# First hand-synchronised version of the whole two-layer ViT tower: tokeniser, both attention blocks, the gated FFN and the expert FFN

A Trainium2 kernel in raw Bass, reviewed for correctness before it was run.

## The reference

~~~python
import numpy as np
import jax
import jax.numpy as jnp
def _softmax(x, axis=-1):
    return jax.nn.softmax(x, axis=axis)
def _gelu(x):
    return jax.nn.gelu(x, approximate=True)
def _silu(x):
    return jax.nn.silu(x)
def _sigmoid(x):
    return jax.nn.sigmoid(x)
def _layernorm(x, axis=-1, eps=1e-05):
    m = jnp.mean(x, axis=axis, keepdims=True)
    v = jnp.var(x, axis=axis, keepdims=True)
    return (x - m) / jnp.sqrt(v + eps)
def _scatter_add(tgt, idx, src, axis=0):
    return tgt.at[idx].add(src)
def _segment_sum(src, seg, n):
    return jax.ops.segment_sum(src, seg, n)
kernel_name = 'mk_vit_tower_d2_tok_img256_r4_5aeefe'
def setup_inputs(seed: int=0):
    np.random.seed(seed)
    _w = jnp.asarray
    def _rec_inputs():
        import jax
        import jax.numpy as jnp
        _rk = jax.random.key(seed)
        x = -0.0003702 + 0.999946 * jax.random.normal(jax.random.fold_in(_rk, 1), (128, 1, 84, 84), jnp.float32)
        return x
    x = _rec_inputs()
    def _L0_tok_setup():
        import jax, jax.numpy as jnp
        import numpy as np
        PH, PW = (64, 25)
        SH, SW = (64, 12)
        def _unfold(x, ph, pw, sh, sw):
            B, C, H, W = x.shape
            nh = (H - ph) // sh + 1
            nw = (W - pw) // sw + 1
            rows = jnp.arange(nh)[:, None] * sh + jnp.arange(ph)[None, :]
            cols = jnp.arange(nw)[:, None] * sw + jnp.arange(pw)[None, :]
            p = x[:, :, rows, :]
            p = p[:, :, :, :, cols]
            p = jnp.transpose(p, (0, 2, 4, 1, 3, 5))
            return p.reshape(B, nh * nw, C * ph * pw)
        key = jax.random.key(seed)
        kx, kw = jax.random.split(key, 2)
        x = jax.random.normal(kx, (64, 1, 64, 1000), dtype=jnp.float32)
        in_dim = 1 * PH * PW
        weight = jax.random.normal(kw, (in_dim, 64), dtype=jnp.float32) / np.sqrt(in_dim).astype(np.float32)
        bias = jnp.zeros((64,), dtype=jnp.float32)
        return {'x': x, 'weight': weight, 'bias': bias}
    _L0_tok_all = _L0_tok_setup()
    _L0_tok_in = {k: v for k, v in _L0_tok_all.items() if k in ('weight', 'bias')}
    del _L0_tok_all
    def _L0_attn_setup():
        import jax, jax.numpy as jnp
        import numpy as np
        B, N, D = (8, 512, 64)
        key = jax.random.key(seed)
        k1, k2, k3, k4 = jax.random.split(key, 4)
        s = D ** (-0.5)
        return {'x': jax.random.normal(k1, (B, N, D), dtype=jnp.float32), 'Wq': jax.random.normal(k2, (D, D), dtype=jnp.float32) * s, 'Wk': jax.random.normal(k3, (D, D), dtype=jnp.float32) * s, 'Wv': jax.random.normal(k4, (D, D), dtype=jnp.float32) * s}
    _L0_attn_all = _L0_attn_setup()
    _L0_attn_in = {k: v for k, v in _L0_attn_all.items() if k in ('Wq', 'Wk', 'Wv')}
    del _L0_attn_all
    def _L0_ffn_setup():
        import jax, jax.numpy as jnp
        import numpy as np
        B, S, H, NH, NE = (4, 256, 64, 4, 4)
        D = H // NH
        EPS = 1e-08
        def layernorm(x, g, b):
            m = jnp.mean(x, axis=-1, keepdims=True)
            v = jnp.mean((x - m) ** 2, axis=-1, keepdims=True)
            return (x - m) / jnp.sqrt(v + EPS) * g + b
        key = jax.random.key(seed)
        ks = jax.random.split(key, 18)
        sc = 0.05
        return {'x': jax.random.normal(ks[0], (B, S, H), jnp.float32), 'hl_w': jax.random.normal(ks[1], (NH, D, H), jnp.float32) * sc, 'hl_b': jax.random.normal(ks[2], (NH, D), jnp.float32) * sc, 'wq': jax.random.normal(ks[3], (NH, NE, D, D), jnp.float32) * sc, 'wk': jax.random.normal(ks[4], (NH, D, D), jnp.float32) * sc, 'wv': jax.random.normal(ks[5], (NH, D, D), jnp.float32) * sc, 'gate_w': jax.random.normal(ks[6], (NH, NE, NE * D), jnp.float32) * sc, 'gate_b': jax.random.normal(ks[7], (NH, NE), jnp.float32) * sc, 'ln_g': jnp.ones((D,), jnp.float32), 'ln_b': jnp.zeros((D,), jnp.float32), 'fc1_w': jax.random.normal(ks[8], (D, D), jnp.float32) * sc, 'fc1_b': jax.random.normal(ks[9], (D,), jnp.float32) * sc, 'fc2_w': jax.random.normal(ks[10], (D, D), jnp.float32) * sc, 'fc2_b': jax.random.normal(ks[11], (D,), jnp.float32) * sc, 'fnorm_g': jnp.ones((D,), jnp.float32), 'fnorm_b': jnp.zeros((D,), jnp.float32), 'fgate_w': jax.random.normal(ks[12], (NH, H), jnp.float32) * sc}
    _L0_ffn_all = _L0_ffn_setup()
    _L0_ffn_in = {k: v for k, v in _L0_ffn_all.items() if k in ('hl_w', 'hl_b', 'wq', 'wk', 'wv', 'gate_w', 'gate_b', 'ln_g', 'ln_b', 'fc1_w', 'fc1_b', 'fc2_w', 'fc2_b', 'fnorm_g', 'fnorm_b', 'fgate_w')}
    del _L0_ffn_all
    def _L1_attn_setup():
        import jax, jax.numpy as jnp
        import numpy as np
        EMBED_DIM = 64
        B, S = (4, 2048)
        key = jax.random.key(seed)
        ks = jax.random.split(key, 9)
        d = EMBED_DIM
        s = 1.0 / np.sqrt(d)
        return {'x': jax.random.normal(ks[0], (B, S, d), dtype=jnp.float32), 'Wq': jax.random.uniform(ks[1], (d, d), jnp.float32, -s, s), 'bq': jax.random.uniform(ks[2], (d,), jnp.float32, -s, s), 'Wk': jax.random.uniform(ks[3], (d, d), jnp.float32, -s, s), 'bk': jax.random.uniform(ks[4], (d,), jnp.float32, -s, s), 'Wv': jax.random.uniform(ks[5], (d, d), jnp.float32, -s, s), 'bv': jax.random.uniform(ks[6], (d,), jnp.float32, -s, s), 'Wo': jax.random.uniform(ks[7], (d, d), jnp.float32, -s, s), 'bo': jax.random.uniform(ks[8], (d,), jnp.float32, -s, s)}
    _L1_attn_all = _L1_attn_setup()
    _L1_attn_in = {k: v for k, v in _L1_attn_all.items() if k in ('Wq', 'bq', 'Wk', 'bk', 'Wv', 'bv', 'Wo', 'bo')}
    del _L1_attn_all
    def _L1_ffn_setup():
        import jax, jax.numpy as jnp
        import numpy as np
        C = 64
        HID = 256
        E = 8
        TEMP = 1.0
        key = jax.random.key(seed)
        ks = jax.random.split(key, 7)
        x = jax.random.normal(ks[0], (8, 4096, C), dtype=jnp.float32)
        W1 = jax.random.normal(ks[1], (C, HID), dtype=jnp.float32) * 0.02
        b1 = jnp.zeros((HID,), dtype=jnp.float32)
        Wg = jax.random.normal(ks[2], (HID, E), dtype=jnp.float32) * 0.02
        bg = jnp.zeros((E,), dtype=jnp.float32)
        Wd = jax.random.normal(ks[3], (E, HID, C), dtype=jnp.float32) * 0.02
        bd = jnp.zeros((E, C), dtype=jnp.float32)
        return {'x': x, 'W1': W1, 'b1': b1, 'Wg': Wg, 'bg': bg, 'Wd': Wd, 'bd': bd}
    _L1_ffn_all = _L1_ffn_setup()
    _L1_ffn_in = {k: v for k, v in _L1_ffn_all.items() if k in ('W1', 'b1', 'Wg', 'bg', 'Wd', 'bd')}
    del _L1_ffn_all
    return {'x': x, 'L0_tok_weight': _L0_tok_in['weight'], 'L0_tok_bias': _L0_tok_in['bias'], 'L0_attn_Wq': _L0_attn_in['Wq'], 'L0_attn_Wk': _L0_attn_in['Wk'], 'L0_attn_Wv': _L0_attn_in['Wv'], 'L0_ffn_hl_w': _L0_ffn_in['hl_w'], 'L0_ffn_hl_b': _L0_ffn_in['hl_b'], 'L0_ffn_wq': _L0_ffn_in['wq'], 'L0_ffn_wk': _L0_ffn_in['wk'], 'L0_ffn_wv': _L0_ffn_in['wv'], 'L0_ffn_gate_w': _L0_ffn_in['gate_w'], 'L0_ffn_gate_b': _L0_ffn_in['gate_b'], 'L0_ffn_ln_g': _L0_ffn_in['ln_g'], 'L0_ffn_ln_b': _L0_ffn_in['ln_b'], 'L0_ffn_fc1_w': _L0_ffn_in['fc1_w'], 'L0_ffn_fc1_b': _L0_ffn_in['fc1_b'], 'L0_ffn_fc2_w': _L0_ffn_in['fc2_w'], 'L0_ffn_fc2_b': _L0_ffn_in['fc2_b'], 'L0_ffn_fnorm_g': _L0_ffn_in['fnorm_g'], 'L0_ffn_fnorm_b': _L0_ffn_in['fnorm_b'], 'L0_ffn_fgate_w': _L0_ffn_in['fgate_w'], 'L1_attn_Wq': _L1_attn_in['Wq'], 'L1_attn_bq': _L1_attn_in['bq'], 'L1_attn_Wk': _L1_attn_in['Wk'], 'L1_attn_bk': _L1_attn_in['bk'], 'L1_attn_Wv': _L1_attn_in['Wv'], 'L1_attn_bv': _L1_attn_in['bv'], 'L1_attn_Wo': _L1_attn_in['Wo'], 'L1_attn_bo': _L1_attn_in['bo'], 'L1_ffn_W1': _L1_ffn_in['W1'], 'L1_ffn_b1': _L1_ffn_in['b1'], 'L1_ffn_Wg': _L1_ffn_in['Wg'], 'L1_ffn_bg': _L1_ffn_in['bg'], 'L1_ffn_Wd': _L1_ffn_in['Wd'], 'L1_ffn_bd': _L1_ffn_in['bd']}
def reference(x, L0_tok_weight, L0_tok_bias, L0_attn_Wq, L0_attn_Wk, L0_attn_Wv, L0_ffn_hl_w, L0_ffn_hl_b, L0_ffn_wq, L0_ffn_wk, L0_ffn_wv, L0_ffn_gate_w, L0_ffn_gate_b, L0_ffn_ln_g, L0_ffn_ln_b, L0_ffn_fc1_w, L0_ffn_fc1_b, L0_ffn_fc2_w, L0_ffn_fc2_b, L0_ffn_fnorm_g, L0_ffn_fnorm_b, L0_ffn_fgate_w, L1_attn_Wq, L1_attn_bq, L1_attn_Wk, L1_attn_bk, L1_attn_Wv, L1_attn_bv, L1_attn_Wo, L1_attn_bo, L1_ffn_W1, L1_ffn_b1, L1_ffn_Wg, L1_ffn_bg, L1_ffn_Wd, L1_ffn_bd):
    import jax
    import jax.numpy as jnp
    def _L0_tok_ref(x, weight, bias):
        import jax, jax.numpy as jnp
        import numpy as np
        PH, PW = (64, 25)
        SH, SW = (64, 12)
        def _unfold(x, ph, pw, sh, sw):
            B, C, H, W = x.shape
            nh = (H - ph) // sh + 1
            nw = (W - pw) // sw + 1
            rows = jnp.arange(nh)[:, None] * sh + jnp.arange(ph)[None, :]
            cols = jnp.arange(nw)[:, None] * sw + jnp.arange(pw)[None, :]
            p = x[:, :, rows, :]
            p = p[:, :, :, :, cols]
            p = jnp.transpose(p, (0, 2, 4, 1, 3, 5))
            return p.reshape(B, nh * nw, C * ph * pw)
        p = _unfold(x, PH, PW, SH, SW)
        return jax.nn.gelu(jnp.einsum('bnk,kd->bnd', p, weight) + bias, approximate=False)
    def _L0_attn_ref(x, Wq, Wk, Wv):
        import jax, jax.numpy as jnp
        import numpy as np
        B, N, D = (8, 512, 64)
        q = jnp.einsum('bnd,ed->bne', x, Wq)
        k = jnp.einsum('bnd,ed->bne', x, Wk)
        v = jnp.einsum('bnd,ed->bne', x, Wv)
        energy = jnp.einsum('bqd,bkd->bqk', q, k)
        scaling = jnp.asarray(x.shape[-1] ** (-0.5), x.dtype)
        att = jax.nn.softmax(energy, axis=-1) * scaling
        out = jnp.einsum('bqk,bkv->bqv', att, v)
        return out
    def _L0_ffn_ref(x, hl_w, hl_b, wq, wk, wv, gate_w, gate_b, ln_g, ln_b, fc1_w, fc1_b, fc2_w, fc2_b, fnorm_g, fnorm_b, fgate_w):
        import jax, jax.numpy as jnp
        import numpy as np
        B, S, H, NH, NE = (4, 256, 64, 4, 4)
        D = H // NH
        EPS = 1e-08
        def layernorm(x, g, b):
            m = jnp.mean(x, axis=-1, keepdims=True)
            v = jnp.mean((x - m) ** 2, axis=-1, keepdims=True)
            return (x - m) / jnp.sqrt(v + EPS) * g + b
        b, s, h = x.shape
        nh, d, _ = wk.shape
        ne = wq.shape[1]
        sx = jnp.einsum('bsh,ndh->bnsd', x, hl_w) + hl_b[None, :, None, :]
        pad = sx == 0
        q = jnp.einsum('bnsd,neod->bneso', sx, wq)
        k = jnp.einsum('bnsd,nod->bnso', sx, wk)
        v = jnp.einsum('bnsd,nod->bnso', sx, wv)
        causal = jnp.where(jnp.tril(jnp.ones((s, s), bool)), 0.0, -jnp.inf).astype(x.dtype)
        scores = jnp.einsum('bnesd,bntd->bnest', q, k) * d ** 0.5 + causal
        att = jax.nn.softmax(scores, axis=-1)
        qkv = jnp.einsum('bnest,bntd->bnesd', att, v)
        qkv = jnp.where(pad[:, :, None], 0.0, qkv)
        out = jnp.transpose(qkv, (0, 1, 3, 2, 4)).reshape(b, nh, s, ne * d)
        gs = jax.nn.softmax(jnp.einsum('bnsf,nef->bnse', out, gate_w) + gate_b[None, :, None, :], axis=-1)
        mixed = jnp.einsum('bnsed,bnse->bnsd', out.reshape(b, nh, s, ne, d), gs)
        resid = sx[jnp.arange(nh), jnp.arange(nh)]
        hn = layernorm(mixed + resid, ln_g, ln_b)
        f_n = jnp.transpose(hn, (0, 2, 1, 3)).reshape(b, s, h)
        fx = f_n.reshape(b, s, nh, d)
        pm = fx == 0
        hx = jnp.where(pm, 0.0, fx @ fc1_w.T + fc1_b)
        hx = jax.nn.relu(hx)
        hx = jnp.where(pm, 0.0, hx @ fc2_w.T + fc2_b)
        hx = layernorm(hx + fx, fnorm_g, fnorm_b)
        fout = hx.reshape(b, s, h)
        fg = jax.nn.softmax(fout @ fgate_w.T, axis=-1)
        return (fout.reshape(b, s, nh, d) * fg[..., None]).reshape(b, s, h)
    def _L1_attn_ref(x, Wq, bq, Wk, bk, Wv, bv, Wo, bo):
        import jax, jax.numpy as jnp
        import numpy as np
        EMBED_DIM = 64
        B, S = (4, 2048)
        d = x.shape[-1]
        scaling = d ** (-0.5)
        q = x @ Wq.T + bq
        k = x @ Wk.T + bk
        v = x @ Wv.T + bv
        scores = jnp.einsum('bsd,btd->bst', q, k) * scaling
        weights = jax.nn.softmax(scores, axis=-1)
        attn = jnp.einsum('bst,btd->bsd', weights, v)
        return attn @ Wo.T + bo
    def _L1_ffn_ref(x, W1, b1, Wg, bg, Wd, bd):
        import jax, jax.numpy as jnp
        import numpy as np
        C = 64
        HID = 256
        E = 8
        TEMP = 1.0
        orig_shape = x.shape
        xf = x.reshape(-1, orig_shape[-1])
        H = jax.nn.gelu(xf @ W1 + b1, approximate=False)
        probs = jax.nn.softmax((H @ Wg + bg) / TEMP, axis=-1)
        assign = jnp.argmax(probs, axis=-1)
        out = jnp.zeros_like(xf)
        for e in range(Wd.shape[0]):
            y = H @ Wd[e] + bd[e]
            sel = (assign == e)[:, None]
            out = out + jnp.where(sel, probs[:, e:e + 1] * y, 0.0)
        return out.reshape(orig_shape)
    h = _L0_tok_ref(x, L0_tok_weight, L0_tok_bias)
    h = h + _L0_attn_ref(_layernorm(h, axis=-1), L0_attn_Wq, L0_attn_Wk, L0_attn_Wv)
    h = h + _L0_ffn_ref(_layernorm(h, axis=-1), L0_ffn_hl_w, L0_ffn_hl_b, L0_ffn_wq, L0_ffn_wk, L0_ffn_wv, L0_ffn_gate_w, L0_ffn_gate_b, L0_ffn_ln_g, L0_ffn_ln_b, L0_ffn_fc1_w, L0_ffn_fc1_b, L0_ffn_fc2_w, L0_ffn_fc2_b, L0_ffn_fnorm_g, L0_ffn_fnorm_b, L0_ffn_fgate_w)
    h = h + _L1_attn_ref(_layernorm(h, axis=-1), L1_attn_Wq, L1_attn_bq, L1_attn_Wk, L1_attn_bk, L1_attn_Wv, L1_attn_bv, L1_attn_Wo, L1_attn_bo)
    h = h + _L1_ffn_ref(_layernorm(h, axis=-1), L1_ffn_W1, L1_ffn_b1, L1_ffn_Wg, L1_ffn_bg, L1_ffn_Wd, L1_ffn_bd)
    return h
_drawn_inputs = setup_inputs
def setup_inputs(seed=0):
    import zlib
    import numpy as np
    out = dict(_drawn_inputs(seed))
    spreads = {'L0_tok_bias': (0.0, 0.1),
     'L0_ffn_ln_g': (1.0, 0.2),
     'L0_ffn_ln_b': (0.0, 0.1),
     'L0_ffn_fnorm_g': (1.0, 0.2),
     'L0_ffn_fnorm_b': (0.0, 0.1),
     'L1_ffn_b1': (0.0, 0.61),
     'L1_ffn_bg': (0.0, 0.347),
     'L1_ffn_bd': (0.0, 0.401)}
    factors = {'L0_ffn_wq': 8.0,
     'L0_ffn_wk': 8.0,
     'L0_ffn_gate_w': 32.154,
     'L0_ffn_gate_b': 22.578,
     'L0_ffn_fc1_w': 4.679,
     'L0_ffn_fc1_b': 8.0,
     'L0_ffn_fc2_w': 3.914,
     'L1_attn_bq': 7.997,
     'L1_attn_bk': 64.0,
     'L1_ffn_W1': 3.65,
     'L1_ffn_Wg': 3.935,
     'L1_ffn_Wd': 8.0}
    for name, (base, spread) in spreads.items():
        noise = np.random.default_rng([zlib.crc32(name.encode()), seed]).standard_normal(out[name].shape)
        drawn = base * np.exp(spread * noise) if base else spread * noise
        out[name] = jnp.asarray(drawn.astype(out[name].dtype))
    for name, factor in factors.items():
        out[name] = (out[name] * factor).astype(out[name].dtype)
    return out
~~~

## The kernel

A first version; none has passed the check yet.

The kernel runs the full tower on one core with batch on the 128 partitions and five tokens along the free axis, so all activations stay in SBUF. The tokeniser is a chain of accumulating matmuls over column pairs that starts as soon as each slice of the image arrives. Query/key and value/output weights are folded together on the chip beforehand, and biases ride in a 65th row. Engines are ordered by explicit semaphores, and `link` makes dependent instructions on one engine wait for each other.

~~~python
import concourse.bass as bass
from concourse import mybir
from contextlib import ExitStack
B, S, D = 128, 5, 64
PH, PW, SW = 64, 25, 12
PAIRS = (SW * (S - 1) + PW + 1) // 2
STEPS = SW // 2
NH, DH, NE = 4, 16, 4
HID, E = 256, 8
KC = HID // 128
EPS, EPS_FFN = 1e-5, 1e-8
S0 = 3
W128 = {}
_at = 0
for _n, _c in (("ident", 128), ("wg", KC * E), ("gate_w", 2 * NE * NH), ("onehot", NH * 128), ("gate_b", NE * NH),
               ("ln_g", D), ("ln_b", D), ("fn_g", D), ("fn_b", D), ("fgate", NH * D), ("bg", E), ("first", E),
               ("bd", S * D)):
    W128[_n] = (_at, _c)
    _at += _c
N128 = _at
W65 = {}
_at = 0
for _n, _c in (("a0_q", D), ("a0_k", D), ("a0_v", D), ("hl_t", D + 1), ("hl", D), ("bd_v", D), ("bd_q", NE * D),
               ("bd_k", D), ("fc1", D), ("fc2", D), ("a1_q", D + 1), ("a1_k", D + 1), ("a1_v", D + 1),
               ("a1_o", D), ("w1", HID), ("bo", D), ("tok_b", S * D), ("ones", 128)):
    W65[_n] = (_at, _c)
    _at += _c
N65 = _at
def vit_tower_kernel(nc: bass.Bass, x: bass.AP, w_tok: bass.AP, w128: bass.AP, w65: bass.AP, wd: bass.AP,
                     out: bass.AP):
    fp32 = mybir.dt.float32
    ALU = mybir.AluOpType
    ACT = mybir.ActivationFunctionType
    X = mybir.AxisListType.X
    ctx = ExitStack()
    with ctx:
        def sb(name, shape):
            return ctx.enter_context(nc.sbuf_tensor(name, shape, fp32))
        def sem(name):
            return ctx.enter_context(nc.semaphore(name))
        x_sb = sb("x_sb", [128, PAIRS, B])
        wt_sb = sb("wt_sb", [128, D + STEPS * 2 * D])
        c128 = sb("c128", [128, N128])
        c65 = sb("c65", [65, N65])
        wd_sb = sb("wd_sb", [128, KC, E * D])
        t0q = sb("t0q", [D, 2 * D])
        t1q = sb("t1q", [D + 1, 2 * D + 1])
        mq = sb("mq", [D, NE * D])
        wf = sb("wf", [D + 1, 2 * D + NE * D])
        h = sb("h", [B, S, D])
        st = sb("st", [B, S, 6])
        ag = sb("ag", [B, S, 2])
        lnv = sb("lnv", [B, S])
        rstd = sb("rstd", [B, S])
        xc = sb("xc", [B, S, D])
        xa = sb("xa", [B, S, D + 1])
        aT = sb("aT", [D + 1, S, B])
        prod = sb("prod", [B, S * S * (D + 1)])
        sc = sb("sc", [B, S, S])
        mx = sb("mx", [B, S])
        p = sb("p", [B, S, S])
        sm = sb("sm", [B, S])
        att = sb("att", [B, S, D])
        sxv = sb("sxv", [B, S, 2 * D])
        fprod = sb("fprod", [B, S * NE * D])
        fs = sb("fs", [B, S, S, NE * NH])
        fm = sb("fm", [B, S, NE * NH])
        fp = sb("fp", [B, S, S, NE * NH])
        fr = sb("fr", [B, S, NE * NH])
        notpad = sb("notpad", [B, S, D])
        om = sb("om", [B, S, NE * D])
        omT = sb("omT", [128, 2 * S, B])
        lg = sb("lg", [B, S, NE * NH])
        gm = sb("gm", [B, S, NH])
        gs = sb("gs", [B, S, NE * NH])
        gr = sb("gr", [B, S, NH])
        y = sb("y", [B, S * NH, DH])
        yc = sb("yc", [B, S * NH, DH])
        sq = sb("sq", [B, S * NH, DH])
        s1 = sb("s1", [B, S * NH])
        s2 = sb("s2", [B, S * NH])
        ls = sb("ls", [B, S * NH])
        rs = sb("rs", [B, S * NH])
        f1 = sb("f1", [B, S, D + 1])
        m1 = sb("m1", [B, S, D])
        m1T = sb("m1T", [D, S, B])
        hT = sb("hT", [D + 1, S, B])
        fo = sb("fo", [B, S, D])
        fg = sb("fg", [B, S, NH])
        fgm = sb("fgm", [B, S])
        fge = sb("fge", [B, S, NH])
        fgr = sb("fgr", [B, S])
        gT = sb("gT", [128, KC, S, B])
        ml = sb("ml", [B, S, E])
        mm_ = sb("mm_", [B, S])
        me = sb("me", [B, S, E])
        mr = sb("mr", [B, S])
        mp = sb("mp", [B, S, E])
        mt = sb("mt", [B, S, E])
        wsel = sb("wsel", [B, S, E])
        wselT = sb("wselT", [S * E, B])
        yprod = sb("yprod", [B, 2, E * D])
        ysum = sb("ysum", [B, S, D])
        fin = sb("fin", [B, S, D])
        c_eps = sb("c_eps", [128, 1])
        c_epsf = sb("c_epsf", [128, 1])
        bank = [ctx.enter_context(nc.psum_tensor(f"bank{i}", [128, 512], fp32)) for i in range(8)]
        def c1(name):
            a, n = W128[name]
            return c128[:, a:a + n]
        def c6(name, rows=65):
            a, n = W65[name]
            return c65[0:rows, a:a + n]
        ident = c1("ident")
        wt_in = sem("wt_in")
        x_in = sem("x_in")
        c128_in = sem("c128_in")
        c65_in = sem("c65_in")
        wd_in = sem("wd_in")
        tok_done = sem("tok_done")
        h_ready = sem("h_ready")
        var_ready = sem("var_ready")
        rstd_ready = sem("rstd_ready")
        xa_ready = sem("xa_ready")
        turned = sem("turned")
        aT_lo = sem("aT_lo")
        aT_hi = sem("aT_hi")
        prep_mm = sem("prep_mm")
        prep_cp = sem("prep_cp")
        prep_dve = sem("prep_dve")
        qv_ready = sem("qv_ready")
        sc_ready = sem("sc_ready")
        exp_ready = sem("exp_ready")
        fproj = sem("fproj")
        sxv_ready = sem("sxv_ready")
        resid_ready = sem("resid_ready")
        om_ready = sem("om_ready")
        om_turned = sem("om_turned")
        omT_a = sem("omT_a")
        omT_b = sem("omT_b")
        gate_ready = sem("gate_ready")
        fc1_ready = sem("fc1_ready")
        hT_ready = sem("hT_ready")
        fc2_ready = sem("fc2_ready")
        w1_ready = sem("w1_ready")
        gT_ready = sem("gT_ready")
        mlog_ready = sem("mlog_ready")
        y_ready = sem("y_ready")
        wsel_ready = sem("wsel_ready")
        wsel_turned = sem("wsel_turned")
        wselT_ready = sem("wselT_ready")
        base_ready = sem("base_ready")
        fin_ready = sem("fin_ready")
        out_done = sem("out_done")
        dve_step = sem("dve_step")
        act_step = sem("act_step")
        block = ctx.enter_context(nc.Block())
        @block.sync
        def _(sp):
            sp.dma_start(wt_sb[:, :], w_tok).then_inc(wt_in, 16)
            for m in range(STEPS):
                last = PAIRS if m == STEPS - 1 else STEPS * (m + 1)
                sp.dma_start(x_sb[:, STEPS * m:last, :], x[:, STEPS * m:last, :]).then_inc(x_in, 16)
            sp.dma_start(wd_sb[:, :, :], wd).then_inc(wd_in, 16)
            sp.wait_ge(fin_ready, 1)
            sp.dma_start(out, fin[:, :, :]).then_inc(out_done, 16)
            sp.wait_ge(out_done, 16)
        @block.gpsimd
        def _(pool):
            pass
        @block.tensor
        def _(pe):
            def mm(o, lhsT, rhs, start=True, stop=True, **k):
                return nc.tensor.matmul(o, lhsT, rhs, start=start, stop=stop, **k)
            pe.wait_ge(c65_in, 16)
            mm(bank[3][0:D, 0:D], c6("a0_q", D), c6("a0_k", D))
            last = None
            for e in range(NE):
                a = W65["bd_q"][0] + e * D
                last = mm(bank[4][0:D, e * D:(e + 1) * D], c65[0:D, a:a + D], c6("bd_k", D))
            mm(bank[5][0:D + 1, 0:D + 1], c6("a1_q", D), c6("a1_k", D))
            mm(bank[5][0:D + 1, D + 1:2 * D + 1], c6("a1_v", D), c6("a1_o", D))
            mm(bank[6][0:D + 1, 0:D], c6("hl_t", D), c6("bd_v", D)).then_inc(prep_mm, 1)
            pe.wait_ge(prep_cp, 2)
            mm(bank[7][0:D + 1, 0:NE * D], c6("hl_t", D), mq[:, :]).then_inc(prep_mm, 1)
            h_ps = bank[0]
            mm(h_ps[:, 0:S * D], c6("ones", 1), c6("tok_b", 1), stop=False, skip_group_check=True)
            pe.wait_ge(wt_in, 16)
            for q in range(PAIRS):
                m, j = divmod(q, STEPS)
                if j == 0 and m < STEPS:
                    pe.wait_ge(x_in, 16 * (m + 1))
                lo = m - 2 if j == 0 else m - 1
                hi = m
                w0 = 0 if j == 0 else D + 2 * D * j
                if lo < 0:
                    w0 -= lo * D
                    lo = 0
                hi = min(hi, S - 1)
                n = hi - lo + 1
                last = mm(h_ps[:, lo * D:(hi + 1) * D], x_sb[:, q, :], wt_sb[:, w0:w0 + n * D],
                          start=False, stop=(q == PAIRS - 1), skip_group_check=True)
            last.then_inc(tok_done, 1)
            def turn(src, rows, k):
                for s in range(S):
                    o = bank[1][0:rows, s * B:(s + 1) * B] if s < S0 else bank[2][0:rows, (s - S0) * B:(s - S0 + 1) * B]
                    t = nc.tensor.transpose(o, src[:, s, 0:rows], ident)
                    if s in (S0 - 1, S - 1):
                        t.then_inc(turned, 1)
            def attention(rows, w, cols):
                for s in range(S):
                    if s == 0:
                        pass
                    o = bank[3][:, s * cols:(s + 1) * cols] if s < S0 else bank[4][:, (s - S0) * cols:(s - S0 + 1) * cols]
                    t = mm(o, aT[0:rows, s, :], w)
                    if s in (S0 - 1, S - 1):
                        t.then_inc(qv_ready, 1)
            pe.wait_ge(c128_in, 16)
            pe.wait_ge(xa_ready, 1)
            turn(xa, D + 1, 0)
            pe.wait_ge(aT_lo, 1)
            pe.wait_ge(aT_hi, 1)
            pe.wait_ge(prep_cp, 6)
            pe.wait_ge(prep_dve, 2)
            attention(D, t0q[:, :], 2 * D)
            pe.wait_ge(xa_ready, 2)
            turn(xa, D + 1, 1)
            pe.wait_ge(aT_lo, 2)
            pe.wait_ge(aT_hi, 2)
            for s in range(S):
                mm(bank[3 + s][:, 0:2 * D + NE * D], aT[:, s, :], wf[:, :]).then_inc(fproj, 1)
            pe.wait_ge(sxv_ready, S)
            for n in range(NH):
                a = W128["onehot"][0] + n * 128
                last = mm(bank[0][:, n * S * DH:(n + 1) * S * DH], c128[0:NH, a:a + 128],
                          sxv[0:NH, :, n * DH:(n + 1) * DH])
            last.then_inc(resid_ready, 1)
            for s in range(S):
                pe.wait_ge(om_ready, s + 1)
                for c in range(2):
                    i = 2 * s + c
                    t = nc.tensor.transpose(bank[3 + i // 4][:, (i % 4) * B:(i % 4 + 1) * B],
                                            om[:, s, c * 128:(c + 1) * 128], ident)
                    if i in (3, 7, 9):
                        t.then_inc(om_turned, 1)
            for s in range(S):
                for c in range(2):
                    i = 2 * s + c
                    if i == 0:
                        pe.wait_ge(omT_a, 1)
                    if i == 4:
                        pe.wait_ge(omT_b, 1)
                    if i == 8:
                        pe.wait_ge(omT_a, 2)
                    a = W128["gate_w"][0] + c * NE * NH
                    last = mm(bank[1][:, s * NE * NH:(s + 1) * NE * NH], omT[:, i, :], c128[:, a:a + NE * NH],
                              start=(c == 0), stop=(c == 1))
            last.then_inc(gate_ready, 1)
            pe.wait_ge(xa_ready, 3)
            turn(f1, D + 1, 2)
            pe.wait_ge(aT_lo, 3)
            mm(bank[3][0:D, 0:S0 * B], c6("fc1"), aT[:, 0:S0, :]).then_inc(fc1_ready, 1)
            pe.wait_ge(aT_hi, 3)
            mm(bank[4][0:D, 0:(S - S0) * B], c6("fc1"), aT[:, S0:S, :]).then_inc(fc1_ready, 1)
            pe.wait_ge(hT_ready, 2)
            for s in range(S):
                last = mm(bank[5][:, s * D:(s + 1) * D], hT[:, s, :], c6("fc2"))
            last.then_inc(fc2_ready, 1)
            pe.wait_ge(xa_ready, 4)
            turn(xa, D + 1, 3)
            pe.wait_ge(aT_lo, 4)
            pe.wait_ge(aT_hi, 4)
            attention(D + 1, t1q[:, :], 2 * D + 1)
            pe.wait_ge(xa_ready, 5)
            turn(xa, D + 1, 4)
            pe.wait_ge(aT_lo, 5)
            pe.wait_ge(aT_hi, 5)
            w1 = W65["w1"][0]
            for c in range(KC):
                wc = c65[:, w1 + c * 128:w1 + (c + 1) * 128]
                mm(bank[3 + 2 * c][:, 0:S0 * B], wc, aT[:, 0:S0, :]).then_inc(w1_ready, 1)
                mm(bank[4 + 2 * c][:, 0:(S - S0) * B], wc, aT[:, S0:S, :]).then_inc(w1_ready, 1)
            pe.wait_ge(gT_ready, 4)
            wg = W128["wg"][0]
            for s in range(S):
                for c in range(KC):
                    last = mm(bank[0][:, s * E:(s + 1) * E], gT[:, c, s, :], c128[:, wg + c * E:wg + (c + 1) * E],
                              start=(c == 0), stop=(c == KC - 1))
            last.then_inc(mlog_ready, 1)
            pe.wait_ge(wd_in, 16)
            for s in range(S):
                for c in range(KC):
                    last = mm(bank[1 + s][:, :], gT[:, c, s, :], wd_sb[:, c, :], start=(c == 0), stop=(c == KC - 1))
                last.then_inc(y_ready, 1)
                if s == 1:
                    pe.wait_ge(wsel_ready, 1)
                    nc.tensor.transpose(bank[7][0:S * E, 0:B], wsel[:, :, :].rearrange("b s e -> b (s e)"),
                                        ident).then_inc(wsel_turned, 1)
                    mm(bank[6][:, 0:S * D], ident, h[:, :, :], stop=False)
                    pe.wait_ge(wselT_ready, 1)
                    mm(bank[6][:, 0:S * D], wselT[:, :], c1("bd")[0:S * E, :], start=False).then_inc(base_ready, 1)
        @block.scalar
        def _(act):
            steps = [0]
            def link(ins):
                steps[0] += 1
                ins.then_inc(act_step, 1)
                act.wait_ge(act_step, steps[0])
            act.dma_start(c65[:, :], w65).then_inc(c65_in, 16)
            act.dma_start(c128[:, :], w128).then_inc(c128_in, 16)
            nc.scalar.preload_act_table_set("gelu_and_others")
            act.wait_ge(prep_mm, 1)
            nc.scalar.copy(t0q[:, 0:D], bank[3][0:D, 0:D]).then_inc(prep_cp, 1)
            nc.scalar.copy(mq[:, :], bank[4][0:D, 0:NE * D]).then_inc(prep_cp, 1)
            nc.scalar.copy(wf[:, D:2 * D], bank[6][0:D + 1, 0:D]).then_inc(prep_cp, 1)
            nc.scalar.copy(wf[:, 0:D], c6("hl")).then_inc(prep_cp, 1)
            nc.scalar.copy(t0q[:, D:2 * D], c6("a0_v", D)).then_inc(prep_cp, 1)
            act.wait_ge(prep_mm, 2)
            nc.scalar.copy(wf[:, 2 * D:], bank[7][0:D + 1, 0:NE * D]).then_inc(prep_cp, 1)
            act.wait_ge(tok_done, 1)
            nc.scalar.activation(h[:, :, :], bank[0][:, 0:S * D].rearrange("b (s d) -> b s d", d=D),
                                 ACT.Gelu).then_inc(h_ready, 1)
            nc.scalar.preload_act_table_set("natural_log_exp_and_others")
            def inverse_std(k, out_, tmp, var, scale, eps):
                act.wait_ge(var_ready, k)
                link(nc.scalar.activation(tmp, var, ACT.Ln, bias=eps[:, :], scale=scale))
                nc.scalar.activation(out_, tmp, ACT.Exp, scale=-0.5).then_inc(rstd_ready, 1)
            def evacuate_turned(k):
                act.wait_ge(turned, 2 * k - 1)
                nc.scalar.copy(aT[:, 0:S0, :], bank[1][0:D + 1, 0:S0 * B].rearrange("d (s b) -> d s b", b=B)
                               ).then_inc(aT_lo, 1)
            def exponent(k, out_, in_, scale=1.0):
                act.wait_ge(sc_ready, k)
                nc.scalar.activation(out_, in_, ACT.Exp, scale=scale).then_inc(exp_ready, 1)
            inverse_std(1, rstd[:, :], lnv[:, :], ag[:, :, 1], 1.0, c_eps)
            evacuate_turned(1)
            exponent(1, p[:, :, :], sc[:, :, :])
            inverse_std(2, rstd[:, :], lnv[:, :], ag[:, :, 1], 1.0, c_eps)
            evacuate_turned(2)
            for s in range(S):
                act.wait_ge(fproj, s + 1)
                nc.scalar.copy(sxv[:, s, :], bank[3 + s][:, 0:2 * D]).then_inc(sxv_ready, 1)
            exponent(2, fp[:, :, :, :], fs[:, :, :, :], scale=float(DH) ** 0.5)
            act.wait_ge(om_turned, 1)
            nc.scalar.copy(omT[:, 0:4, :], bank[3][:, :].rearrange("p (i b) -> p i b", b=B)).then_inc(omT_a, 1)
            act.wait_ge(om_turned, 3)
            nc.scalar.copy(omT[:, 8:10, :], bank[5][:, 0:2 * B].rearrange("p (i b) -> p i b", b=B)).then_inc(omT_a, 1)
            exponent(3, gs[:, :, :], lg[:, :, :])
            inverse_std(3, rs[:, :], ls[:, :], s2[:, :], 1.0 / DH, c_epsf)
            evacuate_turned(3)
            inverse_std(4, rs[:, :], ls[:, :], s2[:, :], 1.0 / DH, c_epsf)
            exponent(4, fge[:, :, :], fg[:, :, :])
            inverse_std(5, rstd[:, :], lnv[:, :], ag[:, :, 1], 1.0, c_eps)
            evacuate_turned(4)
            exponent(5, p[:, :, :], sc[:, :, :], scale=float(D) ** -0.5)
            inverse_std(6, rstd[:, :], lnv[:, :], ag[:, :, 1], 1.0, c_eps)
            nc.scalar.preload_act_table_set("gelu_and_others")
            evacuate_turned(5)
            for c in range(KC):
                act.wait_ge(w1_ready, 2 * c + 1)
                nc.scalar.activation(gT[:, c, 0:S0, :], bank[3 + 2 * c][:, 0:S0 * B].rearrange("p (s b) -> p s b", b=B),
                                     ACT.Gelu).then_inc(gT_ready, 1)
                act.wait_ge(w1_ready, 2 * c + 2)
                nc.scalar.activation(gT[:, c, S0:S, :],
                                     bank[4 + 2 * c][:, 0:(S - S0) * B].rearrange("p (s b) -> p s b", b=B),
                                     ACT.Gelu).then_inc(gT_ready, 1)
            nc.scalar.preload_act_table_set("natural_log_exp_and_others")
            exponent(6, me[:, :, :], mt[:, :, :])
            act.wait_ge(wsel_turned, 1)
            nc.scalar.copy(wselT[:, :], bank[7][0:S * E, 0:B]).then_inc(wselT_ready, 1)
        @block.vector
        def _(dve):
            V = nc.vector
            steps = [0]
            def link(ins):
                steps[0] += 1
                ins.then_inc(dve_step, 1)
                dve.wait_ge(dve_step, steps[0])
            def over(ap, n, at):
                shape = list(ap.shape)
                return ap.unsqueeze(at).broadcast_to(shape[:at] + [n] + shape[at:])
            link(V.memset(xa[:, :, D:D + 1], 1.0))
            link(V.memset(f1[:, :, D:D + 1], 1.0))
            link(V.memset(hT[D:D + 1, :, :], 1.0))
            link(V.memset(fs[:, :, :, :], -1e30))
            V.memset(c_eps[:, :], EPS)
            link(V.memset(c_epsf[:, :], EPS_FFN))
            dve.wait_ge(prep_mm, 1)
            V.tensor_copy(t1q[:, 0:D + 1], bank[5][0:D + 1, 0:D + 1]).then_inc(prep_dve, 1)
            V.tensor_tensor(t1q[:, D + 1:], bank[5][0:D + 1, D + 1:2 * D + 1], c6("bo"), ALU.add).then_inc(prep_dve, 1)
            def normalise(k_h, k_var, k_rstd):
                for s in range(S):
                    last = V.bn_stats(st[:, s, :], h[:, s, :])
                link(last)
                for s in range(S):
                    last = V.bn_aggr(ag[:, s, :], st[:, s, :])
                last.then_inc(var_ready, 1)
                dve.wait_ge(var_ready, k_var)
                link(V.tensor_tensor(xc[:, :, :], h[:, :, :], over(ag[:, :, 0], D, 2), ALU.subtract))
                dve.wait_ge(rstd_ready, k_rstd)
                V.tensor_tensor(xa[:, :, 0:D], xc[:, :, :], over(rstd[:, :], D, 2), ALU.mult).then_inc(xa_ready, 1)
            def evacuate_turned(k):
                dve.wait_ge(turned, 2 * k)
                V.tensor_copy(aT[:, S0:S, :], bank[2][0:D + 1, 0:(S - S0) * B].rearrange("d (s b) -> d s b", b=B)
                              ).then_inc(aT_hi, 1)
            def attention(k, width, scale):
                cols = width + D
                for i, (a, b) in enumerate(((0, S0), (S0, S))):
                    dve.wait_ge(qv_ready, 2 * (k - 1) + i + 1)
                    n = b - a
                    qb = bank[3 + i][:, 0:n * cols].rearrange("b (s c) -> b s c", c=cols)[:, :, 0:width]
                    pr = prod[:, a * S * width:b * S * width].rearrange("b (s t d) -> b s t d", t=S, d=width)
                    link(V.tensor_tensor(pr, over(qb, S, 2), over(xa[:, :, 0:width], n, 1), ALU.mult))
                    link(V.tensor_reduce(sc[:, a:b, :], pr, X, ALU.add))
                link(V.tensor_reduce(mx[:, :], sc[:, :, :], X, ALU.max))
                V.tensor_tensor(sc[:, :, :], sc[:, :, :], over(mx[:, :], S, 2), ALU.subtract).then_inc(sc_ready, 1)
                dve.wait_ge(exp_ready, {1: 1, 2: 5}[k])
                link(V.tensor_reduce(sm[:, :], p[:, :, :], X, ALU.add))
                link(V.reciprocal(sm[:, :], sm[:, :]))
                link(V.scalar_tensor_tensor(p[:, :, :], p[:, :, :], scale, over(sm[:, :], S, 2), ALU.mult, ALU.mult))
                pr = prod[:, 0:S * S * D].rearrange("b (s t d) -> b s t d", t=S, d=D)
                for i, (a, b) in enumerate(((0, S0), (S0, S))):
                    n = b - a
                    vb = bank[3 + i][:, 0:n * cols].rearrange("b (s c) -> b s c", c=cols)[:, :, width:cols]
                    last = V.tensor_tensor(pr[:, :, a:b, :], over(vb, S, 1), over(p[:, :, a:b], D, 3), ALU.mult)
                link(last)
                link(V.tensor_reduce(att[:, :, :], pr.rearrange("b s t d -> b s d t"), X, ALU.add))
                link(V.tensor_tensor(h[:, :, :], h[:, :, :], att[:, :, :], ALU.add))
            def inner_norm(k_var, g, b, out_):
                link(V.tensor_reduce(s1[:, :], y[:, :, :], X, ALU.add))
                link(V.scalar_tensor_tensor(yc[:, :, :], over(s1[:, :], DH, 2), -1.0 / DH, y[:, :, :], ALU.mult, ALU.add))
                link(V.tensor_tensor(sq[:, :, :], yc[:, :, :], yc[:, :, :], ALU.mult))
                V.tensor_reduce(s2[:, :], sq[:, :, :], X, ALU.add).then_inc(var_ready, 1)
                dve.wait_ge(rstd_ready, k_var)
                link(V.tensor_tensor(yc[:, :, :], yc[:, :, :], over(rs[:, :], DH, 2), ALU.mult))
                ys = yc[:, :, :].rearrange("b (s n) d -> b s (n d)", n=NH)
                link(V.tensor_tensor(ys, ys, over(g, S, 1), ALU.mult))
                return V.tensor_tensor(out_, ys, over(b, S, 1), ALU.add)
            dve.wait_ge(h_ready, 1)
            normalise(1, 1, 1)
            evacuate_turned(1)
            attention(1, D, float(D) ** -0.5)
            normalise(2, 2, 2)
            evacuate_turned(2)
            for s in range(S):
                dve.wait_ge(sxv_ready, s + 1)
                n = s + 1
                q4 = bank[3 + s][:, 2 * D:2 * D + NE * D].rearrange("b (e c) -> b e c", e=NE)
                pr = fprod[:, 0:n * NE * D]
                link(V.tensor_tensor(pr.rearrange("b (e t c) -> b e t c", e=NE, c=D), over(q4, n, 2),
                                     over(sxv[:, 0:n, 0:D], NE, 1), ALU.mult))
                for e in range(NE):
                    last = V.tensor_reduce(fs[:, s, 0:n, e * NH:(e + 1) * NH],
                                           pr[:, e * n * D:(e + 1) * n * D].rearrange("b (t h d) -> b t h d", h=NH, d=DH),
                                           X, ALU.add)
                link(last)
            link(V.tensor_scalar(notpad[:, :, :], sxv[:, :, 0:D], 0.0, None, ALU.not_equal))
            link(V.tensor_reduce(fm[:, :, :], fs[:, :, :, :].rearrange("b s t c -> b s c t"), X, ALU.max))
            V.tensor_tensor(fs[:, :, :, :], fs[:, :, :, :], over(fm[:, :, :], S, 2), ALU.subtract).then_inc(sc_ready, 1)
            dve.wait_ge(exp_ready, 2)
            link(V.tensor_reduce(fr[:, :, :], fp[:, :, :, :].rearrange("b s t c -> b s c t"), X, ALU.add))
            link(V.reciprocal(fr[:, :, :], fr[:, :, :]))
            link(V.tensor_tensor(fp[:, :, :, :], fp[:, :, :, :], over(fr[:, :, :], S, 2), ALU.mult))
            for s in range(S):
                n = s + 1
                pr = fprod[:, 0:n * NE * D].rearrange("b (t c) -> b t c", t=n)
                for t in range(n):
                    v4 = sxv[:, t, D:2 * D].rearrange("b (h d) -> b h d", h=NH)
                    p4 = fp[:, s, t, :].rearrange("b (e h) -> b e h", h=NH)
                    last = V.tensor_tensor(pr[:, t, :].rearrange("b (e h d) -> b e h d", e=NE, h=NH),
                                           over(v4, NE, 1), over(p4, DH, 3), ALU.mult)
                link(last)
                link(V.tensor_reduce(om[:, s, :], pr.rearrange("b t c -> b c t"), X, ALU.add))
                o4 = om[:, s, :].rearrange("b (e c) -> b e c", e=NE)
                V.tensor_tensor(o4, o4, over(notpad[:, s, :], NE, 1), ALU.mult).then_inc(om_ready, 1)
            dve.wait_ge(om_turned, 2)
            V.tensor_copy(omT[:, 4:8, :], bank[4][:, :].rearrange("p (i b) -> p i b", b=B)).then_inc(omT_b, 1)
            dve.wait_ge(gate_ready, 1)
            link(V.tensor_tensor(lg[:, :, :], bank[1][:, 0:S * NE * NH].rearrange("b (s c) -> b s c", s=S),
                                 over(c1("gate_b"), S, 1), ALU.add))
            lgv = lg[:, :, :].rearrange("b s (e h) -> b s h e", h=NH)
            link(V.tensor_reduce(gm[:, :, :], lgv, X, ALU.max))
            V.tensor_tensor(lg[:, :, :].rearrange("b s (e h) -> b s e h", h=NH),
                            lg[:, :, :].rearrange("b s (e h) -> b s e h", h=NH), over(gm[:, :, :], NE, 2),
                            ALU.subtract).then_inc(sc_ready, 1)
            dve.wait_ge(exp_ready, 3)
            link(V.tensor_reduce(gr[:, :, :], gs[:, :, :].rearrange("b s (e h) -> b s h e", h=NH), X, ALU.add))
            link(V.reciprocal(gr[:, :, :], gr[:, :, :]))
            g4 = gs[:, :, :].rearrange("b s (e h) -> b s e h", h=NH)
            link(V.tensor_tensor(g4, g4, over(gr[:, :, :], NE, 2), ALU.mult))
            o3 = om[:, :, :].rearrange("b s (c d) -> b (s c) d", d=DH)
            pr = fprod[:, 0:S * NE * D]
            link(V.tensor_tensor(pr.rearrange("b (c d) -> b c d", d=DH), o3,
                                 over(gs[:, :, :].rearrange("b s c -> b (s c)"), DH, 2), ALU.mult))
            yv = y[:, :, :].rearrange("b (s n) d -> b s (n d)", n=NH)
            link(V.tensor_reduce(yv, pr.rearrange("b (s e c) -> b s c e", s=S, e=NE), X, ALU.add))
            dve.wait_ge(resid_ready, 1)
            y4 = y[:, :, :].rearrange("b (s n) d -> b s n d", n=NH)
            link(V.tensor_tensor(y4, y4, bank[0][:, 0:S * D].rearrange("b (n s d) -> b s n d", n=NH, s=S), ALU.add))
            inner_norm(3, c1("ln_g"), c1("ln_b"), f1[:, :, 0:D]).then_inc(xa_ready, 1)
            dve.wait_ge(xa_ready, 3)
            evacuate_turned(3)
            V.tensor_scalar(m1[:, :, :], f1[:, :, 0:D], 0.0, None, ALU.not_equal)
            dve.wait_ge(aT_lo, 3)
            dve.wait_ge(aT_hi, 3)
            link(V.tensor_scalar(m1T[:, :, :], aT[0:D, :, :], 0.0, None, ALU.not_equal))
            dve.wait_ge(fc1_ready, 1)
            V.scalar_tensor_tensor(hT[0:D, 0:S0, :], bank[3][0:D, 0:S0 * B].rearrange("d (s b) -> d s b", b=B), 0.0,
                                   m1T[:, 0:S0, :], ALU.max, ALU.mult).then_inc(hT_ready, 1)
            dve.wait_ge(fc1_ready, 2)
            V.scalar_tensor_tensor(hT[0:D, S0:S, :], bank[4][0:D, 0:(S - S0) * B].rearrange("d (s b) -> d s b", b=B), 0.0,
                                   m1T[:, S0:S, :], ALU.max, ALU.mult).then_inc(hT_ready, 1)
            dve.wait_ge(fc2_ready, 1)
            link(V.tensor_tensor(yv, bank[5][:, 0:S * D].rearrange("b (s d) -> b s d", s=S), m1[:, :, :], ALU.mult))
            link(V.tensor_tensor(yv, yv, f1[:, :, 0:D], ALU.add))
            link(inner_norm(4, c1("fn_g"), c1("fn_b"), fo[:, :, :]))
            pr = fprod[:, 0:S * NH * D].rearrange("b (s n c) -> b s n c", s=S, n=NH)
            link(V.tensor_tensor(pr, over(fo[:, :, :], NH, 2),
                                 over(c1("fgate").rearrange("b (n c) -> b n c", n=NH), S, 1), ALU.mult))
            link(V.tensor_reduce(fg[:, :, :], pr, X, ALU.add))
            link(V.tensor_reduce(fgm[:, :], fg[:, :, :], X, ALU.max))
            V.tensor_tensor(fg[:, :, :], fg[:, :, :], over(fgm[:, :], NH, 2), ALU.subtract).then_inc(sc_ready, 1)
            dve.wait_ge(exp_ready, 4)
            link(V.tensor_reduce(fgr[:, :], fge[:, :, :], X, ALU.add))
            link(V.reciprocal(fgr[:, :], fgr[:, :]))
            link(V.tensor_tensor(fge[:, :, :], fge[:, :, :], over(fgr[:, :], NH, 2), ALU.mult))
            fo3 = fo[:, :, :].rearrange("b s (n d) -> b (s n) d", n=NH)
            link(V.tensor_tensor(yc[:, :, :], fo3, over(fge[:, :, :].rearrange("b s n -> b (s n)"), DH, 2), ALU.mult))
            link(V.tensor_tensor(h[:, :, :], h[:, :, :], yc[:, :, :].rearrange("b (s n) d -> b s (n d)", n=NH), ALU.add))
            normalise(3, 5, 5)
            evacuate_turned(4)
            attention(2, D + 1, 1.0)
            normalise(4, 6, 6)
            evacuate_turned(5)
            dve.wait_ge(mlog_ready, 1)
            link(V.tensor_tensor(ml[:, :, :], bank[0][:, 0:S * E].rearrange("b (s e) -> b s e", s=S),
                                 over(c1("bg"), S, 1), ALU.add))
            link(V.tensor_reduce(mm_[:, :], ml[:, :, :], X, ALU.max))
            V.tensor_tensor(mt[:, :, :], ml[:, :, :], over(mm_[:, :], E, 2), ALU.subtract).then_inc(sc_ready, 1)
            dve.wait_ge(exp_ready, 6)
            link(V.tensor_reduce(mr[:, :], me[:, :, :], X, ALU.add))
            link(V.reciprocal(mr[:, :], mr[:, :]))
            link(V.tensor_tensor(mp[:, :, :], me[:, :, :], over(mr[:, :], E, 2), ALU.mult))
            link(V.tensor_reduce(mm_[:, :], mp[:, :, :], X, ALU.max))
            link(V.tensor_tensor(mt[:, :, :], mp[:, :, :], over(mm_[:, :], E, 2), ALU.is_equal))
            link(V.tensor_tensor(mt[:, :, :], mt[:, :, :], over(c1("first"), S, 1), ALU.mult))
            link(V.tensor_reduce(mm_[:, :], mt[:, :, :], X, ALU.max))
            link(V.tensor_tensor(mt[:, :, :], mt[:, :, :], over(mm_[:, :], E, 2), ALU.is_equal))
            V.tensor_tensor(wsel[:, :, :], mt[:, :, :], mp[:, :, :], ALU.mult).then_inc(wsel_ready, 1)
            dve.wait_ge(wsel_ready, 1)
            for s in range(S):
                dve.wait_ge(y_ready, s + 1)
                pr = yprod[:, s % 2, :].rearrange("b (e c) -> b e c", e=E)
                link(V.tensor_tensor(pr, bank[1 + s][:, :].rearrange("b (e c) -> b e c", e=E),
                                     over(wsel[:, s, :], D, 2), ALU.mult))
                link(V.tensor_reduce(ysum[:, s, :], pr.rearrange("b e c -> b c e"), X, ALU.add))
            dve.wait_ge(base_ready, 1)
            V.tensor_tensor(fin[:, :, :], bank[6][:, 0:S * D].rearrange("b (s d) -> b s d", s=S), ysum[:, :, :],
                            ALU.add).then_inc(fin_ready, 1)
def kernel(**inputs):
    import numpy as np
    import concourse.bacc as _bacc
    from concourse import mybir as _mybir
    from concourse.bass_utils import run_bass_kernel_spmd as _run
    i = {k: np.asarray(v) for k, v in inputs.items()}
    f = np.float32
    x = i["x"][:, 0, :PH, :2 * PAIRS].reshape(B, PH, PAIRS, 2).transpose(3, 1, 2, 0).reshape(128, PAIRS, B)
    wt = i["L0_tok_weight"].reshape(PH, PW, D)
    tok = np.zeros((2, PH, D + STEPS * 2 * D), f)
    tok[0, :, 0:D] = wt[:, PW - 1]
    for j in range(STEPS):
        for c in range(2):
            a = D + 2 * D * j
            tok[c, :, a:a + D] = wt[:, SW + 2 * j + c]
            tok[c, :, a + D:a + 2 * D] = wt[:, 2 * j + c]
    tok = tok.reshape(128, -1)
    w128 = np.zeros((128, N128), f)
    w65 = np.zeros((65, N65), f)
    def put(pack, table, name, block, at=0):
        a = table[name][0] + at
        pack[:block.shape[0], a:a + block.shape[1]] = block
    put(w128, W128, "ident", np.eye(128, dtype=f))
    put(w128, W128, "wg", i["L1_ffn_Wg"].reshape(KC, 128, E).transpose(1, 0, 2).reshape(128, -1))
    gw = np.zeros((NE, NH, DH, NE, NH), f)
    gate_w = i["L0_ffn_gate_w"].reshape(NH, NE, NE, DH)
    for n in range(NH):
        gw[:, n, :, :, n] = gate_w[n].transpose(1, 2, 0)
    put(w128, W128, "gate_w", gw.reshape(2, 128, NE * NH).transpose(1, 0, 2).reshape(128, -1))
    put(w128, W128, "onehot", np.repeat(np.eye(NH, dtype=f), 128, axis=1))
    put(w128, W128, "gate_b", np.broadcast_to(i["L0_ffn_gate_b"].T.reshape(1, -1), (128, NE * NH)))
    for n, src in (("ln_g", "ln_g"), ("ln_b", "ln_b"), ("fn_g", "fnorm_g"), ("fn_b", "fnorm_b")):
        put(w128, W128, n, np.broadcast_to(np.tile(i["L0_ffn_" + src], NH)[None], (128, D)))
    put(w128, W128, "fgate", np.broadcast_to(i["L0_ffn_fgate_w"].reshape(1, -1), (128, NH * D)))
    put(w128, W128, "bg", np.broadcast_to(i["L1_ffn_bg"][None], (128, E)))
    put(w128, W128, "first", np.broadcast_to(np.arange(E, 0, -1, dtype=f)[None], (128, E)))
    bd = np.zeros((S, E, S, D), f)
    for s in range(S):
        bd[s, :, s, :] = i["L1_ffn_bd"]
    put(w128, W128, "bd", bd.reshape(S * E, S * D))
    def heads(w):
        m = np.zeros((NH, DH, NH, DH), f)
        for n in range(NH):
            m[n, :, n, :] = w[n]
        return m.reshape(D, D)
    def same(w):
        return heads(np.broadcast_to(w, (NH, DH, DH)))
    def col(a, b):
        return np.concatenate([a, b.reshape(-1, 1)], axis=1)
    def row(a, b):
        return np.concatenate([a, b.reshape(1, -1)], axis=0)
    put(w65, W65, "a0_q", i["L0_attn_Wq"])
    put(w65, W65, "a0_k", i["L0_attn_Wk"])
    put(w65, W65, "a0_v", i["L0_attn_Wv"].T)
    hl = i["L0_ffn_hl_w"].reshape(D, D)
    put(w65, W65, "hl_t", col(hl, i["L0_ffn_hl_b"].reshape(-1)))
    put(w65, W65, "hl", row(hl.T, i["L0_ffn_hl_b"].reshape(-1)))
    put(w65, W65, "bd_v", heads(i["L0_ffn_wv"].transpose(0, 2, 1)))
    for e in range(NE):
        put(w65, W65, "bd_q", heads(i["L0_ffn_wq"][:, e]), e * D)
    put(w65, W65, "bd_k", heads(i["L0_ffn_wk"]))
    put(w65, W65, "fc1", row(same(i["L0_ffn_fc1_w"].T), np.tile(i["L0_ffn_fc1_b"], NH)))
    put(w65, W65, "fc2", row(same(i["L0_ffn_fc2_w"].T), np.tile(i["L0_ffn_fc2_b"], NH)))
    put(w65, W65, "a1_q", col(i["L1_attn_Wq"], i["L1_attn_bq"]))
    put(w65, W65, "a1_k", col(i["L1_attn_Wk"], i["L1_attn_bk"]))
    put(w65, W65, "a1_v", col(i["L1_attn_Wv"], i["L1_attn_bv"]))
    put(w65, W65, "a1_o", i["L1_attn_Wo"].T)
    put(w65, W65, "w1", row(i["L1_ffn_W1"], i["L1_ffn_b1"]))
    put(w65, W65, "bo", row(np.zeros((D, D), f), i["L1_attn_bo"]))
    put(w65, W65, "tok_b", np.tile(i["L0_tok_bias"], S)[None])
    put(w65, W65, "ones", np.ones((1, 128), f))
    wd = i["L1_ffn_Wd"].transpose(1, 0, 2).reshape(KC, 128, E * D).transpose(1, 0, 2)
    nc = _bacc.Bacc("TRN2", target_bir_lowering=False, num_devices=1)
    arrays, args = {}, []
    for name, a in (("x", x), ("w_tok", tok), ("w128", w128), ("w65", w65), ("wd", wd)):
        arrays[f"in_{name}"] = np.ascontiguousarray(a)
        args.append(nc.dram_tensor(f"in_{name}", a.shape, _mybir.dt.from_np(a.dtype), kind="ExternalInput").ap())
    args.append(nc.dram_tensor("out_0", (B, S, D), _mybir.dt.from_np(np.dtype(f)), kind="ExternalOutput").ap())
    vit_tower_kernel(nc, *args)
    r = _run(nc, [arrays], core_ids=[0])
    return r.results[0]["out_0"]
~~~

## The check

The check is the build for the chip, then a run in the instruction-level simulator with its race detector on. The run must end, and the outputs must be finite and agree with the reference within bounds. The ways it can end:

A. it passes
B. a data race: two accesses to the same memory (SBUF, PSUM or DRAM) that nothing orders, a PSUM bank conflict among them
C. a semaphore race: a wait that different increments can meet, or an increment or clear that is not ordered with a wait and can change what the wait sees
D. deadlock or hang: instructions wait on each other for ever, whether the build finds the cycle, the simulator stops, or the run times out
E. NaN or inf turns up in an output or on the way
F. wrong values: finite, but they differ from the reference by more than the check allows
G. a read of memory that was never written or still holds another tile's data, or an access out of bounds
H. the build refuses the kernel: no space, an operand or instruction that the hardware rules do not allow, or a check of the builder such as low-precision accumulation
I. the chip stops the program with an error

## The review, before the run

**Input DMAs (highest risk).** SP queues six loads back to back, each `.then_inc(x_in, 16)` on the same semaphore, with no wait between them. PE consumes them piecewise with `pe.wait_ge(x_in, 16 * (m + 1))`. The first wait asks for 16 while up to 96 can be in flight.

The Trainium skill's page "DMA: Bandwidth & Descriptors" says a DMA's 16 is the sum of up to 16 independently finishing engines. It says completion is not FIFO per issuing engine, and that two in-flight DMAs sharing a semaphore can meet an intermediate wait early. So 12 increments from slice 0 plus 4 from slice 1 also reach 16. PE may then read `x_sb[:, q, :]` before it has landed.

Only the last wait, at 96, is unambiguous. No line closes this. The other loads (`wt_in`, `c65_in`, `c128_in`, `wd_in`) have one DMA per semaphore and wait for its full count.

**Compute semaphores.** Each has one producing engine.
- `turned` gets 2 per turn over 5 turns. ACT waits for 2k−1 and DVE for 2k.
- `var_ready`, `rstd_ready`, `sc_ready` and `exp_ready` each reach 6, in the same order on ACT and DVE. The attention waits `{1: 1, 2: 5}` fit.
- `xa_ready` reaches 5, `prep_cp` 6 and `prep_dve` 2.
- `om_turned` rises at i = 3, 7 and 9.
- `omT_a` (ACT) and `omT_b` (DVE) are kept separate.

**Deadlock.** PE pauses at `s == 1` for `wsel_ready`. That needs only `mlog_ready` and exponential 6, both issued earlier. No cycle found.

**PSUM banks.**
- Banks 1/2: ACT and DVE evacuate different banks, and `aT_lo`/`aT_hi` guard the rewrite.
- Banks 3–7 in `fproj`: DVE reads a bank only after ACT's `sxv_ready`.
- Bank 0 passes from gelu to residual to expert logits, each ordered through `h_ready`/`xa_ready`.
- Banks 1–5 for the expert output are freed by `aT_lo`, `aT_hi` and `gT_ready` 4. Bank 6 is freed by `gT_ready` as well.
- No unordered pair found.

**Accumulation.** Bank 0 opens with one `start=True` over all 320 columns, and later column pieces use `start=False`. The gate and expert-logit groups finish both chunks before the next start in their bank. The widest outputs are 387 and 512 columns, within one bank.

**Same-engine hazards.** Most DVE read-after-write goes through `link` or a self-wait such as `dve.wait_ge(xa_ready, 3)`; `xa` in attention and `om` come back through PE's waits. ACT links Ln to Exp. In-place `sc`, `fs`, `lg` and `fg` pass through ACT and return by `exp_ready`.

**Indices.**
- Tokeniser offset is 12(m−s)+2j+c. q=30 covers tokens 3 and 4, and q=36 only token 4 with tap 24. PAIRS=37 fits the six slices.
- The residual uses partition n for head n, as the reference's `sx[arange, arange]` requires.
- Gate columns are (expert, head), matching `gate_b.T`.
- `t1q` is 65×129, and `bo` enters through the ones row because the probabilities sum to one.

**Uninitialised reads.** The ones columns of `xa`, `f1` and `hT` are memset. `fs` is filled with -1e30 before causal writes. None found.

**Numerics.** The masked value scaled by 4 is −4e30, finite, and its exponential is 0. Variances get eps before Ln. Key biases scaled by 64 mostly cancel in the max subtraction. Argmax ties resolve to the first expert.

**Build.** SBUF use is well under 208 KiB. DVE `tensor_tensor` operands have at most three free dims and at most one PSUM input. Matmuls mix a flat output with a two-dimensional moving operand (`aT[:, 0:S0, :]`), which is a small doubt.

The place that deserves the least trust is the shared `x_in` with its intermediate waits. Whether the detector treats DMAs of one queue as ordered decides the outcome.

A 33, B 5, C 48, D 2, E 1, F 4, G 1, H 5, I 1.

Forecast: C

## The result

The version failed with a semaphore race.

~~~text
SemaphoreRace: PE (I-81) waits for semaphore $101 x_in >= 16, which can be met by SP (I-53) (incremented it to 16) and also by SP (I-58) (incremented it to 96): on hardware the wait may pass after either.
~~~

## The repair

A later version passed the same check. Against the failing version:

~~~diff
--- before.py
+++ after.py
@@ -113,7 +113,7 @@
             return c65[0:rows, a:a + n]
         ident = c1("ident")
         wt_in = sem("wt_in")
-        x_in = sem("x_in")
+        x_in = [sem(f"x_in{m}") for m in range(STEPS)]
         c128_in = sem("c128_in")
         c65_in = sem("c65_in")
         wd_in = sem("wd_in")
@@ -160,7 +160,7 @@
             sp.dma_start(wt_sb[:, :], w_tok).then_inc(wt_in, 16)
             for m in range(STEPS):
                 last = PAIRS if m == STEPS - 1 else STEPS * (m + 1)
-                sp.dma_start(x_sb[:, STEPS * m:last, :], x[:, STEPS * m:last, :]).then_inc(x_in, 16)
+                sp.dma_start(x_sb[:, STEPS * m:last, :], x[:, STEPS * m:last, :]).then_inc(x_in[m], 16)
             sp.dma_start(wd_sb[:, :, :], wd).then_inc(wd_in, 16)
             sp.wait_ge(fin_ready, 1)
             sp.dma_start(out, fin[:, :, :]).then_inc(out_done, 16)
@@ -189,7 +189,7 @@
             for q in range(PAIRS):
                 m, j = divmod(q, STEPS)
                 if j == 0 and m < STEPS:
-                    pe.wait_ge(x_in, 16 * (m + 1))
+                    pe.wait_ge(x_in[m], 16)
                 lo = m - 2 if j == 0 else m - 1
                 hi = m
                 w0 = 0 if j == 0 else D + 2 * D * j
~~~

## Why

The fault lies in two lines that share one semaphore. In the SP block a loop of `STEPS` = 6 trips issues six loads with no wait between them, each ending in `.then_inc(x_in, 16)`. PE consumes them by threshold: at each `j == 0` with `m < STEPS` it runs `pe.wait_ge(x_in, 16 * (m + 1))`. The thresholds are 16, 32, 48, 64, 80 and 96.

The counter runs from 0 to 96, since six loads add 16 each. The wait for 16 is the one at q = 0, m = 0, the only place in the code that waits on `x_in` for 16. The message names that wait as PE (I-81).

It pairs the wait with two increments: SP (I-53), which brought the semaphore to 16, and SP (I-58), which brought it to 96. The value 96 is 6 × 16, the full count of all six loads. I-53 to I-58 are also six consecutive numbers, which fits the six unrolled `dma_start` calls.

The author's scheme needs load 0 to be the one that satisfies the first threshold. Nothing makes that so. SP does not wait for one load before issuing the next, and the loads' completions are not ordered against each other. A later load's increments count toward 16 just as well as the first load's.

The shape makes this concrete. Both sides of every load have 128 as their slowest dimension, so each load runs on 16 engines and contributes sixteen separate +1 steps. Twelve steps from slice 0 and four from slice 1 make 16 while four engines' shares of slice 0 are still in flight. PE would then start `mm(..., x_sb[:, q, :], ...)` on columns that are not all there.

The thresholds 32 to 80 have the same weakness, since loads beyond the one meant can fill them. The wait for 96 needs every increment and is sound. The tool reported only the first wait, so whether it would have named the others is not shown.

The repair replaces the single `x_in` by `x_in = [sem(f"x_in{m}") for m in range(STEPS)]`. Load m increments `x_in[m]`, and PE waits for `x_in[m]` to reach 16. Each semaphore now has exactly one incrementing DMA, and 16 is its full count. Passing the wait therefore means that this load has landed, whatever the other loads have done.

This is a cure and not a way round the check: the partial-sum mixture above can no longer occur. The loads stay in flight together, so the overlap of loading with the tokeniser matmuls is kept.

The three changed lines all serve this one purpose, and the diff contains no others. Indices are unaffected. Slice 5 runs to `PAIRS` = 37 and so carries both m = 5 and the tail q = 36, for which `m < STEPS` is false and no wait is needed.

The single-load semaphores `wt_in`, `c65_in`, `c128_in` and `wd_in` already had the sound form and were left alone. The later version passed the same check, so no second fault in this kernel was waiting behind this one for that check to find.

The evidence does not settle how often the early pass would occur in practice. It also does not show whether a wait on `x_in` between the SP loads would have passed; that alternative is not run.

## On a chip

Yes, it can do harm: the wait for 16 may pass before slice 0 has fully landed, and PE would multiply stale SBUF bytes into bank 0, giving wrong values with no error raised by the semaphore. This rests on the Trainium skill's page "DMA: Bandwidth & Descriptors", which reports stale partitions on trn2 when two in-flight DMAs shared a semaphore, and their disappearance once each in-flight buffer had its own. This kernel was not run on a chip.

## The review in hindsight

The review was right, and it put the fault first. The deciding step was to set "SP queues six loads back to back, each `.then_inc(x_in, 16)` on the same semaphore, with no wait between them" against `pe.wait_ge(x_in, 16 * (m + 1))`. It then worked out that "12 increments from slice 0 plus 4 from slice 1 also reach 16".

It also separated the sound wait from the others: only 96, the total, cannot be met early. The tool's message names the first of these waits and the same shared semaphore, with the first and the last of the six increments as the pair; it does not spell out the partial sums.

The doubt it kept open was "Whether the detector treats DMAs of one queue as ordered". The run answers that for this case: loads issued in order by SP were not accepted as ordered increments. The page it relied on already said that completion is not FIFO per issuing engine, so C could have carried more weight against A's 33.

Its other clearances (banks, uninitialised columns, accumulation, indices, build) agree with the later version, which passed with only the `x_in` lines changed.

## What to carry to other kernels

When one engine issues several DMAs without waiting and another consumes them piece by piece, look for a threshold below the semaphore's total in flight. Such a wait can be met by a mixture of completions, because DMAs from one queue need not complete in issue order and each counts up in partial steps. Give each in-flight load its own semaphore and wait for its full 16; where loads in flight together do share a semaphore, check that each wait on it asks for the sum of everything that can have been issued on it by then, leaving out only loads that the issuing engine starts after it has itself waited for all the loads that the wait counts.
